# A change to a kernel

A Trainium2 kernel in raw Bass. Each change is traced through the code before it is run; then its result is given, and at the end why.

## The inputs

From the reference program:

~~~python
kernel_name = 'mk_prb_d1_jaxref_r8_cccf64'
_drawn_inputs = setup_inputs
def setup_inputs(seed: int=0):
    np.random.seed(seed)
    _w = jnp.asarray
    def _L0_attn_setup():
        import jax, jax.numpy as jnp
        import numpy as np
        HIDDEN = 256
        NUM_HEADS = 16
        Q_A_RANK = 192
        KV_A_RANK = 64
        Q_NOPE = 128
        Q_ROPE = 64
        Q_HEAD = Q_NOPE + Q_ROPE
        V_HEAD = 128
        K_PE = Q_ROPE
        ROPE_THETA = 10000.0
        ROPE_SCALE = 1.0
        EPS = 1e-06
        def rms_norm(x, w):
            var = jnp.mean(jnp.square(x), axis=-1, keepdims=True)
            return x * jax.lax.rsqrt(var + EPS) * w
        def rotate_half(x):
            x1, x2 = jnp.split(x, 2, axis=-1)
            return jnp.concatenate([-x2, x1], axis=-1)
        def apply_rotary(x, cos, sin):
            return x * cos + rotate_half(x) * sin
        key = jax.random.key(seed)
        ks = jax.random.split(key, 9)
        def init(k, shape):
            fan_in = shape[0]
            return (jax.random.normal(k, shape, dtype=jnp.float32) / np.sqrt(fan_in)).astype(jnp.float32)
        B, S = (2, 256)
        return {'h': jax.random.normal(ks[0], (B, S, HIDDEN), dtype=jnp.float32), 'w_q_a': init(ks[1], (HIDDEN, Q_A_RANK)), 'g_q_a': jnp.ones((Q_A_RANK,), dtype=jnp.float32), 'w_q_b': init(ks[2], (Q_A_RANK, NUM_HEADS * Q_HEAD)), 'w_kv_a': init(ks[3], (HIDDEN, KV_A_RANK + K_PE)), 'g_kv_a': jnp.ones((KV_A_RANK,), dtype=jnp.float32), 'w_kv_b': init(ks[4], (KV_A_RANK, NUM_HEADS * (Q_NOPE + V_HEAD))), 'w_o': init(ks[5], (NUM_HEADS * V_HEAD, HIDDEN))}
    _L0_attn_in = _L0_attn_setup()
    def _L0_ffn_setup():
        import jax, jax.numpy as jnp
        import numpy as np
        B, S, H = (2, 128, 256)
        E, K, F = (64, 8, 96)
        CAP = 64
        key = jax.random.key(seed)
        k1, k2, k3, k4, k5 = jax.random.split(key, 5)
        scale_h = 1.0 / np.sqrt(H)
        scale_f = 1.0 / np.sqrt(F)
        return {'hidden_states': jax.random.normal(k1, (B, S, H), jnp.float32), 'router_w': jax.random.normal(k2, (E, H), jnp.float32) * scale_h, 'w_gate': jax.random.normal(k3, (E, H, F), jnp.float32) * scale_h, 'w_up': jax.random.normal(k4, (E, H, F), jnp.float32) * scale_h, 'w_down': jax.random.normal(k5, (E, F, H), jnp.float32) * scale_f}
    _L0_ffn_in = _L0_ffn_setup()
    _d = {'L0_attn_h': _L0_attn_in['h'], 'L0_attn_w_q_a': _L0_attn_in['w_q_a'], 'L0_attn_g_q_a': _L0_attn_in['g_q_a'], 'L0_attn_w_q_b': _L0_attn_in['w_q_b'], 'L0_attn_w_kv_a': _L0_attn_in['w_kv_a'], 'L0_attn_g_kv_a': _L0_attn_in['g_kv_a'], 'L0_attn_w_kv_b': _L0_attn_in['w_kv_b'], 'L0_attn_w_o': _L0_attn_in['w_o'], 'L0_ffn_router_w': _L0_ffn_in['router_w'], 'L0_ffn_w_gate': _L0_ffn_in['w_gate'], 'L0_ffn_w_up': _L0_ffn_in['w_up'], 'L0_ffn_w_down': _L0_ffn_in['w_down']}
    _x0 = _d['L0_attn_h']
    _d['L0_attn_h'] = jax.random.normal(jax.random.fold_in(jax.random.key(seed), 1), (4, 512, 256), dtype=_x0.dtype)
    del _x0
    return _d
def setup_inputs(seed=0):
    import zlib
    import numpy as np
    out = dict(_drawn_inputs(seed))
    spreads = {'L0_attn_g_q_a': (1.0, 0.2), 'L0_attn_g_kv_a': (1.0, 0.2)}
    factors = {}
    for name, (base, spread) in spreads.items():
        noise = np.random.default_rng([zlib.crc32(name.encode()), seed]).standard_normal(out[name].shape)
        drawn = base * np.exp(spread * noise) if base else spread * noise
        out[name] = jnp.asarray(drawn.astype(out[name].dtype))
    for name, factor in factors.items():
        out[name] = (out[name] * factor).astype(out[name].dtype)
    return out
~~~

## The kernel

This version passes the check below. Parts that the changes do not touch are left out, as marked.

~~~python
from contextlib import ExitStack
import concourse.bass as bass
from concourse import mybir
ALU = mybir.AluOpType
ACT = mybir.ActivationFunctionType
AX = mybir.AxisListType
F32 = mybir.dt.float32
F16 = mybir.dt.float16
BF16 = mybir.dt.bfloat16
U32 = mybir.dt.uint32
P = 128
B, S, H = 4, 512, 256
T = B * S
NH, NOPE, ROPE, VD = 16, 128, 64, 128
RQ, RK = 192, 64
E, TOPK, F, CAP = 64, 8, 96, 64
NB = T // P
QB = S // P
HP = NH // 2
NC = H // P
SCALE = float((NOPE + ROPE) ** -0.5)
LN_EPS, RMS_EPS = 1e-5, 1e-6
W_KV, W_RT, W_W = RQ, RQ + RK + ROPE, RQ + RK + ROPE + E
A_DUP, A_KV, A_PE, A_RT, A_W = RQ, RQ + 64, RQ + 64 + RK, RQ + 64 + RK + ROPE, RQ + 64 + RK + ROPE + E
R_WT, R_W = H, H + E
MROWS = T + CAP
C_COS, C_SIN, C_ID, C_KEY, C_OFF, C_SLOT, C_MASK, C_W = 0, 256, 512, 640, 656, 658, 659, 787
QT = 32
NT = S // QT
TORDER = [[4 * i + n for i in (3, 0, 2, 1) for n in range(4)]]
TORDER += [[t for n in range(NT // 2) for t in (NT - 1 - n, n)]] * (B - 1)
UNITS = B * NT * 2
DVE_NORM = (12, 13, 14, 15)
def pair_of(hd):
    return hd // 8 * 4 + hd % 2 * 2 + hd // 4 % 2
HORDER = sorted(range(NH), key=lambda hd: (pair_of(hd), hd))
PAIRS = E // 2
ROUNDS = 9
def table():
    import numpy as np
    c = np.zeros((P, C_W), np.float32)
    pos = np.arange(S, dtype=np.float32)
    inv = (1.0 / np.float32(10000.0) ** (np.arange(0, ROPE, 2, dtype=np.float32) / np.float32(ROPE))).astype(np.float32)
    ang = (pos[:, None] * inv[None, :]).astype(np.float32)
    cos, sin = np.cos(ang).astype(np.float32), np.sin(ang).astype(np.float32)
    for i in range(QB):
        rows = slice(i * P, (i + 1) * P)
        c[:, C_COS + i * 64:C_COS + (i + 1) * 64] = np.concatenate([cos[rows], cos[rows]], 1)
        c[:, C_SIN + i * 64:C_SIN + (i + 1) * 64] = np.concatenate([-sin[rows], sin[rows]], 1)
    p = np.arange(P)
    c[:, C_ID:C_ID + P] = np.eye(P)
    c[:, C_KEY:C_KEY + NB] = T - (p[:, None] + P * np.arange(NB)[None, :])
    c[:, C_OFF + 1] = np.where(p < CAP, 0, MROWS)
    c[:, C_SLOT] = p % CAP
    c[:, C_MASK:C_MASK + P] = np.where(p[None, :] > p[:, None] % QT, -1e30, 0.0)
    return c
def mla_moe_kernel(nc, h, w_q_a, g_q_a, w_q_b, w_kv_a, g_kv_a, w_kv_b, w_o, router_w, w_gate, w_up,
# ... lines 58 to 60 left out
    rows_d = nc.dram_tensor("token_rows", [T + CAP, R_W], F32, kind="Internal").ap()
    first_d = nc.dram_tensor("first_tokens", [E, CAP], F32, kind="Internal").ap()
    moe_d = nc.dram_tensor("moe_sums", [2 * MROWS, H], F32, kind="Internal").ap()
    with ExitStack() as ctx:
        def sb(name, shape, dt):
            return ctx.enter_context(nc.sbuf_tensor(name, shape, dt))
        def sem(name):
            return ctx.enter_context(nc.semaphore(name))
        qreg = sb("queries", [P, B * HP * 2 * 2 * S], F16)
        Q = qreg[:, :].rearrange("p (b t c l n) -> p b t c l n", b=B, t=NT, c=2, l=2)
        QW = qreg[:, :].rearrange("p (b t c l k m q) -> p b t c l k m q", b=B, t=NT, c=2, l=2, k=4, m=2)
        OUTS = qreg[:, :].rearrange("p (r i h l w q) -> p r i h l w q", r=B, i=QB, h=2, l=2, w=HP)
        KT = sb("keys_t", [P, 2, T], F16)
        V = sb("values", [P, NB, RK], F32)
        WVO = sb("w_values_out", [P, 2, HP, H], F16)
# ... lines 76 to 79 left out
        KM = sb("first_of_halves", [P, 8 * ROUNDS + CAP], F32)
        EIGHT = sb("eight_keys", [P, 8], F32)
        K64 = sb("first_of_all", [E, CAP], F32)
        KX = sb("first_by_slot", [P, PAIRS], F32)
        ROWNO = sb("slot_rows", [P, PAIRS], F32)
        EMPTY = sb("slot_empty", [P, PAIRS], F32)
# ... lines 86 to 88 left out
        def room(n):
            a = early[:, at[0]:at[0] + n]
            at[0] += n
            return a
# ... lines 93 to 96 left out
        WKV = room(NH * 256).rearrange("p (h n) -> p h n", h=NH)
        WO = room(NH * H).rearrange("p (h n) -> p h n", h=NH)
        AL = room(NB * A_W).rearrange("p (j n) -> p j n", n=A_W)
        wa_at = at[0]
        WA = room(NC * W_W).rearrange("p (c n) -> p c n", c=NC)
# ... lines 102 to 111 left out
        den = room(3 * NB).rearrange("p (a j) -> p a j", a=3)
# ... lines 113 to 117 left out
        WT = [x_sb.rearrange("p j n -> p (j n)")[:, 3 * NB * E + 320 * n:3 * NB * E + 320 * n + 320] for n in range(2)]
        LR, SEL, EX = (x_sb.rearrange("p j n -> p (j n)")[:, i * NB * E:(i + 1) * NB * E]
                            .rearrange("p (j e) -> p j e", e=E) for i in range(3))
        SELK = LR.rearrange("p (j a) e -> p j a e", a=2)
        assert wa_at + NC * W_W + H >= wa_at + T // 2 and wa_at >= 3 * HP * 2 * S
        KEYT = early[:, wa_at:wa_at + T // 2]
        assert TOPK == 8 and CAP % 8 == 0 and 8 * ROUNDS >= CAP
        ROPA, ROPB = (xnT[:, 0, i * NB * E:(i + 1) * NB * E].rearrange("p (j e) -> p j e", e=E) for i in range(2))
        KHL = xnT[:, 1, :].bitcast(F16).rearrange("p (l j n) -> p l j n", l=2, n=P)
        work = sb("work", [P, 13824], F32)
        xb0 = sb("expert_rows0", [P, R_W], F32)
        wcol = sb("slot_weights", [P, 2], F32)
        WCOL = [wcol[:, n:n + 1] for n in range(2)]
        idx = sb("indices", [P, 8], U32)
        at[0] = 0
        def lot(n):
            a = work[:, at[0]:at[0] + n]
            at[0] += n
            return a
        WC0 = lot(2 * NH * P // 2).bitcast(F16).rearrange("p (l n) -> p l n", l=2)
        WC1 = lot(NH * P // 2).bitcast(F16)
        QA = lot(4 * T // 2).bitcast(F16).rearrange("p (l j c t) -> p l j c t", l=2, c=2, t=P)
        QAH = [work[:, at[0] + 512 * g:at[0] + 512 * g + 512] for g in range(3)] + [qa_last]
        QAH = [a.bitcast(F16).rearrange("p (n t) -> p n t", n=4) for a in QAH]
        QAL = AL[:, :, 0:P].bitcast(F16)
        QR = [lot(512).rearrange("p (h n) -> p h n", h=4) for _ in range(2)]
        RT = [lot(256).rearrange("p (h n) -> p h n", h=4) for _ in range(2)]
        rows_at = at[0]
        ROWS = lot(NB * R_W).rearrange("p (j n) -> p j n", n=R_W)
        at[0] = 0
        PR = [lot(2 * S).rearrange("p (s k) -> p s k", s=2) for _ in range(4)]
        PT = lot(2 * 2 * S).rearrange("p (c s k) -> p c s k", c=2, s=2)
        XB = [xb0[:, :], lot(R_W)]
        Y = [lot(H) for _ in range(2)]
        XBT = lot(H).rearrange("p (c n) -> p c n", c=NC)
        EG, D1, RG, GR, HM = (lot(F) for _ in range(5))
        HMT = lot(P)
# ... lines 155 to 160 left out
        WGU = []
        WD = []
# ... lines 163 to 166 left out
        MA, MB, XR, OUT = ([lot(H) for _ in range(4)] for _ in range(4))
        nmax = small[:, 0:8].rearrange("p (g s) -> p g s", s=2)
        sums = small[:, 8:16].rearrange("p (g s) -> p g s", s=2)
        rinv = small[:, 16:24].rearrange("p (g s) -> p g s", s=2)
        bank = ctx.enter_context(nc.psum_tensor("psum", [P, 8, 512], F32))
        s_cst, s_wa, s_g, s_whead, s_wo = (sem(n) for n in ("s_cst", "s_wa", "s_g", "s_whead", "s_wo"))
        s_x = [sem(f"s_x{g}") for g in range(QB)]
        s_zrow, s_rowsd, s_moe0 = sem("s_zrow"), sem("s_rowsd"), sem("s_moe0")
        s_dv = sem("s_dve_step")
        s_var, s_sd, s_xn, s_xt, s_xte = (sem(n) for n in ("s_var", "s_sd", "s_xn", "s_xt", "s_xte"))
        s_rt, s_rte, s_a, s_al, s_ssq = (sem(n) for n in ("s_rt", "s_rte", "s_a", "s_al", "s_ssq"))
        s_rv, s_rsd, s_rr = (sem(n) for n in ("s_rv", "s_rsd", "s_rr"))
        s_cb, s_wt, s_wte, s_cmb, s_vo = (sem(n) for n in ("s_cb", "s_wt", "s_wte", "s_cmb", "s_vo"))
        s_hic, s_loc, s_hivo, s_lovo, s_pehi, s_pelo = (
            sem(n) for n in ("s_hic", "s_loc", "s_hivo", "s_lovo", "s_pehi", "s_pelo"))
        s_warm = sem("s_warm")
        s_ropk, s_den, s_rowsw = sem("s_ropk"), sem("s_den"), sem("s_rowsw")
        s_v, s_kr, s_khi, s_klo, s_ktd = (sem(n) for n in ("s_v", "s_kr", "s_khi", "s_klo", "s_ktd"))
        s_qahi, s_qalo = sem("s_qahi"), sem("s_qalo")
        s_qad = [sem(f"s_qad{g}") for g in range(QB)]
        s_sub, s_ex, s_sel, s_selk, s_selt, s_key = (
            sem(n) for n in ("s_sub", "s_ex", "s_sel", "s_selk", "s_selt", "s_key"))
        s_tk, s_first, s_firstd, s_kx, s_no = (sem(n) for n in ("s_tk", "s_first", "s_firstd", "s_kx", "s_no"))
        s_proj, s_ropa, s_cos, s_rope, s_nope, s_qt, s_qhi, s_qlo = (
            sem(n) for n in ("s_proj", "s_ropa", "s_cos", "s_rope", "s_nope", "s_qt", "s_qhi", "s_qlo"))
# ... lines 192 to 205 left out
        def unit(g):
            b, v, c = g // (2 * NT), g // 2 % NT, g % 2
            return b, TORDER[b][v], c
        def keys(t):
            return QT * (t + 1)
        def blocks(t):
            return t // 4 + 1
        def normed_by_dve(g):
            return sum(unit(n)[1] in DVE_NORM for n in range(g + 1))
        def heads(a, n=NH):
            return a.rearrange("p (h n) -> p h n", h=n)
        def after(eng, semaphore, value):
            if not isinstance(value, int) or value > 0:
                eng.wait_ge(semaphore, value)
        def one(i):
            return bass.ds(i, 1)
        @block.sync
        def _(sp):
# ... lines 224 to 232 left out
            sp.wait_ge(s_zrow, 1)
            sp.dma_start(rows_d[T:T + CAP, :], zrow[0:CAP, :]).then_inc(s_rowsd, 16)
            sp.dma_start(moe_d.rearrange("(a p) n -> p a n", p=P),
                         zrow[:, 0:H].unsqueeze(1).broadcast_to([P, 2 * MROWS // P, H])).then_inc(s_moe0, 16)
            rows_v = rows_d[0:T, :].rearrange("(j p) n -> p j n", p=P)
            sp.wait_ge(s_xn, QB)
            sp.dma_start(rows_v[:, :, 0:H], ROWS[:, :, 0:H]).then_inc(s_rowsd, 16)
            def keys_across(l, semaphore):
                sp.wait_ge(semaphore, 2)
                sp.dma_start_transpose(KT[:, l, :].rearrange("p (j t) -> p j t", t=P),
                                       KHL[:, l, :, :].rearrange("p j n -> p (j n)")).then_inc(s_ktd, 16)
            def queries_across(g):
                a = slice(4 * g, 4 * g + 4)
                sp.wait_ge(s_qahi, 4 * g + 4)
                sp.dma_start_transpose(QA[:, 0, a, :, :].rearrange("p j c t -> p (j c) t"),
                                       QAH[g].rearrange("p n t -> p (n t)")).then_inc(s_qad[g], 16)
                for j in range(4 * g, 4 * g + 4):
                    sp.wait_ge(s_qalo, j + 1)
                    sp.dma_start_transpose(QA[:, 1, j, :, :], QAL[:, j, :]).then_inc(s_qad[g], 16)
            for g in range(QB):
                queries_across(g)
            keys_across(0, s_khi)
            keys_across(1, s_klo)
            sp.wait_ge(s_rowsw, 1)
            sp.dma_start(rows_v[:, :, R_WT:R_W], ROWS[:, :, R_WT:R_W]).then_inc(s_rowsd, 16)
            def slot_weights(k, n, p):
                sp.wait_ge(s_xb[k], n * 16)
                for e in range(2):
                    r = slice(e * CAP, (e + 1) * CAP)
                    sp.dma_start(WCOL[k][r, :], XB[k][r, bass.ds(p * 2 + (R_WT + e), 1)],
                                 allow_slow_non_contiguous=True).then_inc(s_wc[k], 16)
            def load_weights(q, p):
                for g, w in enumerate((w_gate, w_up)):
                    sp.dma_start(WGU[q][:, :, g, :],
                                 w[bass.ds(p * 2, 2), :, :].rearrange("e (p c) f -> p e (c f)", c=NC))\
                        .then_inc(s_w[q], 16)
                sp.dma_start(WD[q][0:F, :, :], w_down[bass.ds(p * 2, 2), :, :].rearrange("e f n -> f e n"))\
                    .then_inc(s_w[q], 16)
            sp.wait_ge(s_rowsd, 48)
            for q in range(2):
                load_weights(q, q)
            sp.wait_ge(s_first, 8)
            sp.dma_start(first_d, K64[:, :]).then_inc(s_firstd, 16)
            sp.wait_ge(s_firstd, 16)
            for e in range(2):
                sp.dma_start(KX[e * CAP:(e + 1) * CAP, :], first_d.rearrange("(a e) c -> e c a", e=2)[e],
                             allow_slow_non_contiguous=True).then_inc(s_kx, 16)
            slot_weights(0, 1, 0)
            sp.wait_ge(s_qt, 4 * NB)
            for q in range(2, 4):
                load_weights(q, q)
            slot_weights(1, 1, 1)
            def refill(hp, last):
                for q in range(4):
                    p = hp * 4 + q
                    if not last or q < 2:
                        sp.wait_ge(s_y, p + 1)
                        slot_weights(q % 2, hp * 2 + q // 2 + 2, p + 2)
                    if not last:
                        sp.wait_ge(s_f, p * 4 + 4)
                        load_weights(q, p + 4)
# ... lines 294 to 300 left out
            def load_base(n, j):
                sp.dma_start(XR[n], x_d[:, one(j), :].rearrange("p a n -> p (a n)")).then_inc(s_bl[n], 16)
                for dst, a in ((MA, 0), (MB, 1)):
                    sp.dma_start(dst[n], moe_v[a][:, one(j), :].rearrange("p a n -> p (a n)")).then_inc(s_bl[n], 16)
            def store(n, j):
                sp.wait_ge(s_o, j + 1)
                sp.dma_start(out_d[:, one(j), :].rearrange("p a n -> p (a n)"), OUT[n]).then_inc(s_out[n], 16)
# ... lines 308 to 318 left out
        def _(pool):
# ... lines 320 to 322 left out
            cosk, sink = (cst[:, c:c + 256].rearrange("p (i n) -> p i n", i=QB).unsqueeze(1)
                          .broadcast_to([P, B, QB, ROPE]) for c in (C_COS, C_SIN))
            pool.wait_ge(s_al, NB)
            pool.tensor_tensor(ROPA.rearrange("p (b i) n -> p b i n", i=QB), kpe, cosk, ALU.mult).then_inc(s_ropk, 1)
            for n in range(2):
                o = 32 * n
                pool.tensor_tensor(ROPB.rearrange("p (b i) n -> p b i n", i=QB)[:, :, :, o:o + 32],
                                   kpe[:, :, :, 32 - o:64 - o], sink[:, :, :, o:o + 32], ALU.mult).then_inc(s_ropk, 1)
            pool.wait_ge(s_ropk, 3)
            pool.tensor_tensor(ROPA, ROPA, ROPB, ALU.add).then_inc(s_kr, 1)
            pool.wait_ge(s_sel, 1)
            for n in range(2):
                a = slice(8 * n, 8 * n + 8)
                pool.tensor_tensor(SELK[:, :, n, :], SEL[:, a, :], cst[:, C_KEY + 8 * n:C_KEY + 8 * n + 8].unsqueeze(2)
                                   .broadcast_to([P, 8, E]), ALU.mult).then_inc(s_selk, 1)
            pool.wait_ge(s_khi, 2)
            pool.tensor_tensor(KHL[:, 1, :, 0:RK], V[:, :, :], KHL[:, 0, :, 0:RK], ALU.subtract).then_inc(s_klo, 1)
            pool.tensor_tensor(KHL[:, 1, :, RK:P], ROPA, KHL[:, 0, :, RK:P], ALU.subtract).then_inc(s_klo, 1)
            pool.wait_ge(s_den, 1)
            pool.tensor_tensor(ROWS[:, :, R_WT:R_W], EX, den[:, 0, :].unsqueeze(2).broadcast_to([P, NB, E]),
                               ALU.mult).then_inc(s_rowsw, 1)
            def fetch(q, p):
                pool.wait_ge(s_no, p + 1)
                after(pool, s_y, p - 1)
                pool.indirect_dma_start(XB[q % 2], None, rows_d,
                                        bass.IndirectOffsetOnAxis(idx[:, 2 * q:2 * q + 1], 0),
                                        bounds_check=T + CAP - 1).then_inc(s_xb[q % 2], 16)
            def norm(g):
                _, t, _ = unit(g)
                pool.wait_ge(s_rin, g + 1)
                for s in range(1 if t in DVE_NORM else 2):
                    x = PR[g % 4][:, s, 0:keys(t)]
                    pool.tensor_scalar(x, x, rinv[:, g % 4, s:s + 1], 1.0, ALU.mult, ALU.mult).then_inc(s_nrm[s], 1)
            def add_rows(q, p):
                pool.wait_ge(s_y, p + 1)
                after(pool, s_add, p * 16)
                pool.indirect_dma_start(moe_d, bass.IndirectOffsetOnAxis(idx[:, 2 * q + 1:2 * q + 2], 0), Y[q % 2], None,
                                        bounds_check=2 * MROWS - 1, compute_op=ALU.add).then_inc(s_add, 16)
            def rope(g, m):
                i = (m // 4) % QB
                qr = QR[m % 4][:, :, 64:P]
                pool.wait_ge(s_nope, g + 1)
                cos = cst[:, C_COS + i * 64:C_COS + (i + 1) * 64].unsqueeze(1).broadcast_to([P, 4, ROPE])
                pool.tensor_tensor(qr, qr, cos, ALU.mult).then_inc(s_cos, 1)
                pool.wait_ge(s_cos, g + 1)
                pool.tensor_tensor(qr, qr, RT[m % 4], ALU.add).then_inc(s_rope, 1)
            with pool.Fori(0, B - 1) as b:
                for m in range(16):
                    rope(b * 16 + m, m)
            for m in range(16):
                if m == 15:
                    pool.wait_ge(s_rowsd, 48)
                    fetch(0, 0)
                rope((B - 1) * 16 + m, m)
            norm(0)
            pool.wait_ge(s_qt, 4 * NB)
            fetch(1, 1)
            pool.wait_ge(s_moe0, 16)
# ... lines 381 to 392 left out
            def base(n, b):
                pool.wait_ge(s_bl[n], b * 48 + 48)
                pool.tensor_tensor(XR[n], XR[n], MA[n], ALU.add).then_inc(s_base, 1)
                pool.wait_ge(s_base, (b * 4 + n) * 2 + 1)
                pool.tensor_tensor(XR[n], XR[n], MB[n], ALU.add).then_inc(s_base, 1)
            with pool.Fori(0, B) as b:
                for n in range(4):
                    base(n, b)
        @block.scalar
        def _(act):
# ... lines 403 to 407 left out
            act.activation(small[:, 40:41], small[:, 40:41], ACT.Sqrt)
            act.dma_start(gq[:, 0:1], g_q_a[0:P].unsqueeze(1)).then_inc(s_g, 16)
            act.dma_start(gq[0:RQ - P, 1:2], g_q_a[P:RQ].unsqueeze(1)).then_inc(s_g, 16)
            act.dma_start(gkv, g_kv_a.unsqueeze(0).broadcast_to([P, RK])).then_inc(s_g, 16)
            def root(g):
                act.wait_ge(s_var, g + 1)
                act.activation(sd[:, 4 * g:4 * g + 4], ve[:, 4 * g:4 * g + 4], ACT.Sqrt).then_inc(s_sd, 1)
# ... lines 415 to 419 left out
            def xt_out(g):
                for c in range(NC):
                    act.wait_ge(s_xt, g * NC + c + 1)
                    act.activation(xnT[:, c, g * S:(g + 1) * S], bank[:, c, :], ACT.Copy).then_inc(s_xte, 1)
            def first_out(j):
                act.wait_ge(s_a, j + 1)
                act.activation(AL[:, j, 0:RQ], bank[:, 2 + j % 2, 0:RQ], ACT.Copy)
                act.activation(AL[:, j, A_DUP:A_W], bank[:, 2 + j % 2, P:W_W], ACT.Copy).then_inc(s_al, 1)
                act.wait_ge(s_al, j + 1)
                if j >= 1:
                    act.wait_ge(s_ssq, j)
                act.activation(sq_junk, AL[:, j, 0:RQ], ACT.Square, accum_out=ssq[:, 0, j:j + 1]).then_inc(s_ssq, 1)
# ... lines 432 to 440 left out
            def qa_high(j):
                act.activation(QAH[j // 4][:, j % 4, :], AL[:, j, 0:A_KV], ACT.Copy, scale=rr[:, 0, j:j + 1])\
                    .then_inc(s_qahi, 1)
            act.wait_ge(s_cb, 4)
            for hd in range(NH + 1):
# ... lines 446 to 476 left out
                if hd == 9:
                    act.wait_ge(s_sub, 1)
                    act.activation(EX, EX, ACT.Exp).then_inc(s_ex, 1)
                if hd >= 8 and hd % 8 == 0:
                    n = hd // 8 - 1
# ... lines 482 to 486 left out
            def four_heads(g, m):
                act.wait_ge(s_ropa, g + 1)
                after(act, s_qt, g - 3)
                act.activation(QR[m % 4].rearrange("p h n -> p (h n)"), bank[:, m % 4, :], ACT.Copy).then_inc(s_nope, 1)
            def q_high(g, b, m):
                act.wait_ge(s_qt, g + 1)
                if m == 4:
                    act.wait_ge(s_ktd, 32)
                n, i = m % 4, m // 4
                act.activation(QW[:, one(b), 4 * i:4 * i + 4, n // 2, 0, :, n % 2, :].rearrange("p a t k q -> p (a t) k q"),
                               bank[:, 4 + n, :].rearrange("p (k t q) -> p t k q", k=4, t=4), ACT.Copy).then_inc(s_qhi, 1)
            def queries(b, last):
                for m in range(16):
                    g = b * 16 + m
                    if not last or m + 2 < 16:
                        four_heads(g + 2, m + 2)
                    if last and m == 15:
                        act.wait_ge(s_proj, 4 * NB)
                        exps(0)
                    q_high(g, b, m)
            def exps(g):
                _, t, _ = unit(g)
                n = blocks(t) * P
                act.wait_ge(s_max, g + 1)
                for s in range(2):
                    ins = act.activation(PR[g % 4][:, s, 0:n], bank[:, 2 * (g % 2) + s, 0:n], ACT.Exp,
                                         bias=nmax[:, g % 4, s:s + 1], accum_out=sums[:, g % 4, s:s + 1])
                ins.then_inc(s_exp, 1)
            def pt_out(g):
                _, t, c = unit(g)
                n = blocks(t) * P
                act.wait_ge(s_pt[1], g + 1)
                act.activation(PT[:, c, 1, 0:n], bank[:, 5, 0:n], ACT.Copy).then_inc(s_pte[1], 1)
            def o_high(v):
                b, t, _ = unit(2 * v)
                act.wait_ge(s_pv, v + 1)
                act.activation(OUTS[:, b // 2, t // 4, b % 2, 0, :, t % 4 * QT:(t % 4 + 1) * QT], heads(bank[:, 6, 0:2 * P], HP),
                               ACT.Copy).then_inc(s_ohi, 1)
            def experts(g):
                f = g % 4
                if f == 0:
                    act.wait_ge(s_f, g + 1)
                    act.activation(XBT.rearrange("p c n -> p (c n)"), bank[:, 7, 0:H], ACT.Copy).then_inc(s_xbt, 1)
                if f == 1:
                    act.wait_ge(s_f, g + 1)
                    act.activation(EG, bank[:, 7, 0:F], ACT.Exp, scale=-1.0).then_inc(s_eg, 1)
                if f == 2:
                    act.wait_ge(s_f, g + 1)
                    act.activation(HMT[0:F, :], bank[0:F, 7, 0:P], ACT.Copy).then_inc(s_hmt, 1)
            act.wait_ge(s_moe0, 16)
            act.wait_ge(s_rowsw, 1)
            four_heads(0, 0)
            four_heads(1, 1)
            queries(0, False)
            with act.Fori(1, B - 1) as b:
                queries(b, False)
            act.wait_ge(s_tk, 3 * ROUNDS)
            queries(B - 1, True)
            exps(1)
            act.wait_ge(s_qt, 4 * NB)
            for p in range(PAIRS):
                g, more = 4 * p, p + 1 < PAIRS
# ... lines 549 to 566 left out
        def _(dve):
            step = [0]
            def link(ins):
                step[0] += 1
                ins.then_inc(s_dv, 1)
                dve.wait_ge(s_dv, step[0])
            def statistics(g):
                dve.wait_ge(s_x[g], 16)
                for j in range(4 * g, 4 * g + 4):
                    ins = dve.bn_stats(bn6[:, j, :], x_sb[:, j, :])
                link(ins)
                for j in range(4 * g, 4 * g + 4):
                    ins = dve.bn_aggr(mv[:, j, :], bn6[:, j, :])
                link(ins)
                dve.tensor_scalar(ve[:, 4 * g:4 * g + 4], mv[:, 4 * g:4 * g + 4, 1], LN_EPS, None, ALU.add)\
                    .then_inc(s_var, 1)
            def rsqrt(y, root, v, t):
                link(dve.reciprocal(y, root))
                link(dve.tensor_tensor(t, y, y, ALU.mult))
                link(dve.tensor_tensor(t, t, v, ALU.mult))
                link(dve.tensor_scalar(t, t, -0.5, 1.5, ALU.mult, ALU.add))
                return dve.tensor_tensor(y, y, t, ALU.mult)
            def normalise(g):
                dve.wait_ge(s_sd, g + 1)
                a = slice(4 * g, 4 * g + 4)
                link(rsqrt(rs[:, a], sd[:, a], ve[:, a], nt[:, a]))
                for j in range(4 * g, 4 * g + 4):
                    ins = dve.tensor_scalar(ROWS[:, j, 0:H], x_sb[:, j, :], mv[:, j, 0:1], rs[:, j:j + 1],
                                            ALU.subtract, ALU.mult)
                ins.then_inc(s_xn, 1)
# ... lines 597 to 602 left out
            dve.wait_ge(s_g, 48)
            dve.tensor_scalar(gs[:, 0:1], gq[:, 0:1], SCALE, None, ALU.mult).then_inc(s_cb, 1)
            dve.tensor_scalar(gs[0:64, 1:2], gq[0:64, 1:2], SCALE, None, ALU.mult).then_inc(s_cb, 1)
            for j in range(NB):
                dve.wait_ge(s_al, j + 1)
# ... lines 608 to 611 left out
                link(ins)
            dve.wait_ge(s_ssq, NB)
            dve.tensor_scalar(rv[:, 0, :], ssq[:, 0, :], 1.0 / RQ, RMS_EPS, ALU.mult, ALU.add).then_inc(s_rv, 1)
            dve.tensor_scalar(rv[:, 1, :], ssq[:, 1, :], 1.0 / RK, RMS_EPS, ALU.mult, ALU.add).then_inc(s_rv, 1)
            dve.wait_ge(s_rsd, 1)
            rsqrt(rr, rsd, rv, rt).then_inc(s_rr, 1)
            dve.wait_ge(s_rr, 1)
            def low_scaled(dst, src, scale, high):
                return dve.scalar_tensor_tensor(out=dst, in0=src, scalar=scale, in1=high, op0=ALU.mult,
                                                op1=ALU.subtract)
            def values_out_low(n):
                dve.wait_ge(s_hivo, n + 1)
                dve.tensor_tensor(WVO[:, 1, n, :], bank[:, n % 2, 0:H], WVO[:, 0, n, :], ALU.subtract)\
                    .then_inc(s_lovo, 1)
            def combined_low(m):
                a = slice(8 * m, 8 * m + 8)
                c = 6 - 4 * m
                dve.wait_ge(s_hic, 2 * m + 2)
                low_scaled(heads(WC0[:, 1, :])[:, a, 0:64], heads(bank[:, c, :], 8), gs[:, 0:1],
                           heads(WC0[:, 0, :])[:, a, 0:64]).then_inc(s_loc, 1)
                low_scaled(heads(WC1)[64:P, a, 0:64], heads(bank[0:64, c + 1, :], 8), gs[0:64, 1:2],
                           heads(WC1)[0:64, a, 0:64]).then_inc(s_loc, 1)
            def qa_low(g):
                for j in range(4 * g, 4 * g + 4):
                    dve.wait_ge(s_qahi, j + 1)
                    low_scaled(QAL[:, j, :], AL[:, j, 0:A_KV], rr[:, 0, j:j + 1], QAH[g][:, j % 4, :]).then_inc(s_qalo, 1)
            def without_best(n):
                for j in range(8 * n, 8 * n + 8):
                    ins = dve.match_replace(LR[:, j, :], M8[:, j, :], AL[:, j, A_RT:A_W], -3e38)
                link(ins)
# ... lines 642 to 651 left out
            logits = AL[:, :, A_RT:A_W]
            dve.tensor_tensor(SEL, LR, logits, ALU.not_equal).then_inc(s_sel, 1)
            dve.tensor_tensor(EX, logits, M8[:, :, 0:1].broadcast_to([P, NB, E]), ALU.subtract).then_inc(s_sub, 1)
            values_out_low(3)
            combined_low(0)
            qa_low(1)
            values_out_low(4)
            qa_low(2)
            qa_low(3)
            dve.wait_ge(s_ex, 1)
            dve.wait_ge(s_sel, 1)
            link(dve.tensor_reduce(den[:, 0, :], EX, AX.X, ALU.add))
            values_out_low(5)
            dve.wait_ge(s_pehi, 2)
            low_scaled(heads(WC0[:, 1, :])[:, :, 64:P], WQ0[:, :, NOPE:RQ], gs[:, 0:1],
                       heads(WC0[:, 0, :])[:, :, 64:P]).then_inc(s_pelo, 1)
            low_scaled(heads(WC1)[64:P, :, 64:P], WQ1[0:64, :, NOPE:RQ], gs[0:64, 1:2],
                       heads(WC1)[0:64, :, 64:P]).then_inc(s_pelo, 1)
            link(dve.tensor_tensor(EX, EX, SEL, ALU.mult))
            link(dve.tensor_reduce(den[:, 1, :], EX, AX.X, ALU.add))
            link(dve.scalar_tensor_tensor(out=den[:, 2, :], in0=den[:, 0, :], scalar=1e-20, in1=den[:, 1, :],
                                          op0=ALU.mult, op1=ALU.add))
            dve.reciprocal(den[:, 0, :], den[:, 2, :]).then_inc(s_den, 1)
            values_out_low(6)
            values_out_low(7)
            combined_low(1)
            def rotate(g, m):
                i = (m // 4) % QB
                pe = heads(bank[:, m % 4, :], 4)[:, :, 64:P]
                sin = cst[:, C_SIN + i * 64:C_SIN + (i + 1) * 64].unsqueeze(1).broadcast_to([P, 4, ROPE])
                halves = "p h (a n) -> p h a n"
                dve.wait_ge(s_proj, g + 1)
                after(dve, s_rope, g - 3)
                dve.tensor_tensor(RT[m % 4].rearrange(halves, a=2), pe.rearrange(halves, a=2)[:, :, ::-1, :],
                                  sin.rearrange(halves, a=2), ALU.mult).then_inc(s_ropa, 1)
            def q_low(g, b, m):
                dve.wait_ge(s_qhi, g + 1)
                n, i = m % 4, m // 4
                q = [QW[:, one(b), 4 * i:4 * i + 4, n // 2, l, :, n % 2, :].rearrange("p a t k q -> p (a t) k q")
                     for l in range(2)]
                dve.tensor_tensor(q[1], bank[:, 4 + n, :].rearrange("p (k t q) -> p t k q", k=4, t=4), q[0],
                                  ALU.subtract).then_inc(s_qlo, 1)
            def first_of_halves(n, half):
                after(dve, s_tk, 3 * n + half)
                dve.tensor_copy(small[0:1, 48 + half:49 + half], cst[0:1, 0:1])
                if half == 0:
                    dve.max(EIGHT[:, :], KEYT).then_inc(s_tk, 1)
                else:
                    dve.match_replace(KEYT, EIGHT[:, :], KEYT, 0.0).then_inc(s_tk, 1)
                    dve.tensor_copy(KM[:, bass.ds(n * 8, 8)], EIGHT[:, :]).then_inc(s_tk, 1)
            def first_of_all(n):
                if n == 0:
                    dve.wait_ge(s_tk, 3 * ROUNDS)
                    dve.tensor_copy(KM[0:E, 8 * ROUNDS:], KM[E:P, 0:CAP]).then_inc(s_tk, 1)
                dve.wait_ge(s_tk, 3 * ROUNDS + 1 + n)
                dve.max(K64[:, 8 * n:8 * n + 8], KM[0:E, :]).then_inc(s_first, 1)
                if n < 7:
                    dve.wait_ge(s_first, n + 1)
                    dve.match_replace(KM[0:E, :], K64[:, 8 * n:8 * n + 8], KM[0:E, :], 0.0).then_inc(s_tk, 1)
            def row_numbers():
                dve.wait_ge(s_kx, 32)
                dve.tensor_scalar(EMPTY[:, :], KX[:, :], 0.0, cst[:, C_SLOT:C_SLOT + 1], ALU.is_equal, ALU.mult)
                link(dve.tensor_scalar(ROWNO[:, :], KX[:, :], -1.0, float(T), ALU.mult, ALU.add))
                link(dve.tensor_tensor(ROWNO[:, :], ROWNO[:, :], EMPTY[:, :], ALU.add))
            def indices(q, p):
                after(dve, s_add, (p - 3) * 16)
                dve.tensor_tensor(idx[:, 2 * q:2 * q + 2], ROWNO[:, one(p)].broadcast_to([P, 2]),
                                  cst[:, C_OFF:C_OFF + 2], ALU.add).then_inc(s_no, 1)
            def queries(b, last):
                for m in range(16):
                    g = b * 16 + m
                    if not last or m + 3 < 16:
                        rotate(g + 3, m + 3)
                    if last and m == 15:
                        row_max(0)
                    if not last and m % 5 in (1, 3):
                        first_of_halves(b * 3 + m // 5, m % 5 // 2)
                    if m > 0:
                        q_low(g - 1, b, m - 1)
                    if last and m < 8:
                        first_of_all(m)
                    if last and m == 11:
                        row_numbers()
                        for q in range(2):
                            indices(q, q)
                if last:
                    row_max(1)
                q_low(b * 16 + 15, b, 15)
            def row_max(g):
                _, t, _ = unit(g)
                dve.wait_ge(s_sc, g + 1)
                x = 2 * (g % 2)
                dve.tensor_reduce(nmax[:, g % 4, :], bank[:, x:x + 2, 0:keys(t)], AX.X, ALU.max, negate=True)\
                    .then_inc(s_max, 1)
            def recip(g):
                _, t, _ = unit(g)
                dve.wait_ge(s_exp, g + 1)
                dve.reciprocal(rinv[:, g % 4, :], sums[:, g % 4, :]).then_inc(s_rin, 1)
                if t in DVE_NORM:
                    x = PR[g % 4][:, 1, 0:keys(t)]
                    dve.wait_ge(s_rin, g + 1)
                    dve.tensor_scalar(x, x, rinv[:, g % 4, 1:2], None, ALU.mult).then_inc(s_nrmv, 1)
            def pt_out(g):
                _, t, c = unit(g)
                n = blocks(t) * P
                dve.wait_ge(s_pt[0], g + 1)
                dve.tensor_copy(PT[:, c, 0, 0:n], bank[:, 4, 0:n]).then_inc(s_pte[0], 1)
            def o_low(v):
                b, t, _ = unit(2 * v)
                dve.wait_ge(s_ohi, v + 1)
                o = [OUTS[:, b // 2, t // 4, b % 2, l, :, t % 4 * QT:(t % 4 + 1) * QT] for l in range(2)]
                dve.tensor_tensor(o[1], heads(bank[:, 6, 0:2 * P], HP), o[0], ALU.subtract).then_inc(s_olo, 1)
            def experts(g):
                p, f = g // 4, g % 4
                q = p % 4
                if f == 1:
                    dve.wait_ge(s_eg, p + 1)
                    dve.tensor_scalar(D1, EG, 1.0, None, ALU.add).then_inc(s_hd, 1)
                    dve.wait_ge(s_hd, p * 3 + 1)
                    dve.reciprocal(RG, D1).then_inc(s_hd, 1)
                    dve.wait_ge(s_hd, p * 3 + 2)
                    dve.tensor_tensor(GR, bank[:, 7, 0:F], RG, ALU.mult).then_inc(s_hd, 1)
                    dve.wait_ge(s_hd, p * 3 + 3)
                    dve.tensor_tensor(HM, bank[:, 7, F:2 * F], GR, ALU.mult).then_inc(s_hm, 1)
                if f == 3:
                    dve.wait_ge(s_f, g + 1)
                    after(dve, s_add, p * 16 - 16)
                    dve.wait_ge(s_wc[q % 2], p // 2 * 32 + 32)
                    dve.tensor_scalar(Y[q % 2], bank[:, 7, 0:H], WCOL[q % 2], None, ALU.mult).then_inc(s_y, 1)
            dve.wait_ge(s_rowsd, 48)
            rotate(0, 0)
            rotate(1, 1)
            rotate(2, 2)
            dve.wait_ge(s_key, 1)
            queries(0, False)
            with dve.Fori(1, B - 1) as b:
                queries(b, False)
            queries(B - 1, True)
            recip(0)
            row_max(2)
            recip(1)
# ... lines 793 to 819 left out
            def finish(b, n):
                j = b * 4 + n
                dve.wait_ge(s_fin, j + 1)
                dve.wait_ge(s_base, j * 2 + 2)
                after(dve, s_out[n], b * 16)
                dve.tensor_tensor(OUT[n], bank[:, n, 0:H], XR[n], ALU.add).then_inc(s_o, 1)
            for n in range(4):
                finish(0, n)
# ... lines 828 to 831 left out
        def _(pe):
# ... lines 833 to 837 left out
            def x_t(g):
                pe.wait_ge(s_xn, g + 1)
                for c in range(NC):
                    if g >= 1:
                        pe.wait_ge(s_xte, (g - 1) * NC + c + 1)
                    for n in range(4):
                        ins = pe.transpose(bank[:, c, n * P:(n + 1) * P], ROWS[:, 4 * g + n, c * P:(c + 1) * P], ident)
                    ins.then_inc(s_xt, 1)
            def first(j):
                pe.wait_ge(s_xte, (j // 4 + 1) * NC)
                if j >= 2:
                    pe.wait_ge(s_al, j - 1)
                for c in range(NC):
                    ins = pe.matmul(bank[:, 2 + j % 2, 0:W_W], xnT[:, c, j * P:(j + 1) * P], WA[:, c, :],
                                    start=(c == 0), stop=(c == NC - 1))
                ins.then_inc(s_a, 1)
# ... lines 854 to 861 left out
            def head_t(hd):
                if hd >= 2:
                    pe.wait_ge(s_wte, hd - 1)
                o = bank[:, 4 + hd % 2, :]
                x = HORDER[hd]
                pe.transpose(o[:, 0:P], WQ0[:, x, 0:NOPE], ident)
                pe.transpose(o[:, P:RQ], WQ1[0:64, x, 0:NOPE], ident[0:64, 0:64])
                pe.transpose(o[:, RQ:256], WKV[0:64, x, 0:NOPE], ident[0:64, 0:64])
                pe.transpose(o[:, 256:320], WKV[0:64, x, NOPE:256], ident[0:64, 0:64]).then_inc(s_wt, 1)
# ... lines 871 to 898 left out
            def project(g, b, m):
                j = b * 4 + m // 4
                n = m % 4
                after(pe, s_nope, g - 3)
                w = [WC0[:, 0, n * S:(n + 1) * S], WC0[:, 1, n * S:(n + 1) * S], WC1[:, n * S:(n + 1) * S]]
                for k, (a, c) in enumerate(((0, 0), (0, 1), (1, 0), (2, 2), (3, 2))):
                    x = QA[:, a % 2, one(j), a // 2, :].rearrange("p j t -> p (j t)")
                    ins = pe.matmul(bank[:, n, :], x, w[c], start=(k == 0), stop=(k == 4))
                ins.then_inc(s_proj, 1)
            def q_t(g, m):
                pe.wait_ge(s_rope, g + 1)
                after(pe, s_qlo, g - 3)
                for k in range(4):
                    ins = pe.transpose(bank[:, 4 + m % 4, k * P:(k + 1) * P], QR[m % 4][:, k, :], ident)
                ins.then_inc(s_qt, 1)
            def queries(b, last):
                for m in range(16):
                    g = b * 16 + m
                    if not last or m + 3 < 16:
                        project(g + 3, b if m + 3 < 16 else b + 1, (m + 3) % 16)
                    if last and m >= 14:
                        pe.wait_ge(s_nope, 4 * NB - 2 * (15 - m))
                        scores(m - 14)
                    q_t(g, m)
# ... lines 923 to 950 left out
            def values(v):
                b, t, _ = unit(2 * v)
                for s in range(2):
                    pe.wait_ge(s_pte[s], 2 * v + 2)
                after(pe, s_olo, v)
                for k in range(blocks(t)):
                    for s in range(2):
                        ins = pe.matmul(bank[64 * s:64 * s + 64, 6, 0:2 * P], V[:, b * QB + k, :],
                                        PT[:, :, s, k * P:(k + 1) * P], start=(k == 0), stop=(k == blocks(t) - 1))
                ins.then_inc(s_pv, 1)
# ... lines 961 to 991 left out
            for g in range(2):
                pe.wait_ge(s_qad[g], 80)
            for m in range(3):
                project(m, 0, m)
# ... lines 996 to 998 left out
            for g in range(2, QB):
                pe.wait_ge(s_qad[g], 80)
            with pe.Fori(1, B - 1) as b:
                queries(b, False)
            pe.wait_ge(s_ktd, 32)
            queries(B - 1, True)
            pe.wait_ge(s_qlo, 4 * NB)
            scores(2)
            probs_t(0)
# ... lines 1008 to 1028 left out
            def project_out(b, n):
                after(pe, s_o, b * 4 + n - 3)
                for hp in range(HP):
                    o = [OUTS[:, b // 2, n, b % 2, l, hp, :] for l in range(2)]
                    for k, (x, w) in enumerate(((0, 0), (0, 1), (1, 0))):
                        ins = pe.matmul(bank[:, n, 0:H], o[x], WVO[:, w, hp, :], start=(hp == 0 and k == 0),
                                        stop=(hp == HP - 1 and k == 2))
                ins.then_inc(s_fin, 1)
# ... lines 1037 to 1041 left out
_INS = ['L0_attn_h', 'L0_attn_w_q_a', 'L0_attn_g_q_a', 'L0_attn_w_q_b', 'L0_attn_w_kv_a', 'L0_attn_g_kv_a',
        'L0_attn_w_kv_b', 'L0_attn_w_o', 'L0_ffn_router_w', 'L0_ffn_w_gate', 'L0_ffn_w_up', 'L0_ffn_w_down']
_OUTS = [((B, S, H), 'float32')]
def kernel(**inputs):
# ... lines 1046 to 1051 left out
    for name in _INS:
        a = _np.ascontiguousarray(inputs[name])
        arrays[f"in_{name}_dram"] = a
        args.append(nc.dram_tensor(f"in_{name}_dram", a.shape, _mybir.dt.from_np(a.dtype), kind="ExternalInput").ap())
    arrays["constants_dram"] = table()
    args.append(nc.dram_tensor("constants_dram", (P, C_W), F32, kind="ExternalInput").ap())
    for i, (shape, dtype) in enumerate(_OUTS):
        dt = _mybir.dt.from_np(_np.dtype(dtype))
        args.append(nc.dram_tensor(f"out_{i}_dram", shape, dt, kind="ExternalOutput").ap())
# ... lines 1061 to 1065 left out
~~~

## The check

Each version is built for the chip and then run in the instruction-level simulator with its race detector on. The run must end, and the outputs must be finite and agree with the reference within bounds. A version can fail by a data race, a semaphore race, a deadlock, NaN or inf, wrong values, a read of memory that it has not written, or a refusal by the build. The simulator fills memory that was never written with NaN and refuses most reads of bytes that still belong to an earlier tile.

## Change 1, to the kernel above

~~~diff
--- before.py
+++ after.py
@@ -36,6 +36,7 @@
 HORDER = sorted(range(NH), key=lambda hd: (pair_of(hd), hd))
 PAIRS = E // 2
 ROUNDS = 9
+SHARE_STEPS = [0, 2, 4, 5, 7]
 def table():
     import numpy as np
     c = np.zeros((P, C_W), np.float32)
@@ -172,6 +173,7 @@
         s_cst, s_wa, s_g, s_whead, s_wo = (sem(n) for n in ("s_cst", "s_wa", "s_g", "s_whead", "s_wo"))
         s_x = [sem(f"s_x{g}") for g in range(QB)]
         s_zrow, s_rowsd, s_moe0 = sem("s_zrow"), sem("s_rowsd"), sem("s_moe0")
+        s_shared = sem("s_shared")
         s_dv = sem("s_dve_step")
         s_var, s_sd, s_xn, s_xt, s_xte = (sem(n) for n in ("s_var", "s_sd", "s_xn", "s_xt", "s_xte"))
         s_rt, s_rte, s_a, s_al, s_ssq = (sem(n) for n in ("s_rt", "s_rte", "s_a", "s_al", "s_ssq"))
@@ -254,7 +256,7 @@
             keys_across(0, s_khi)
             keys_across(1, s_klo)
             sp.wait_ge(s_rowsw, 1)
-            sp.dma_start(rows_v[:, :, R_WT:R_W], ROWS[:, :, R_WT:R_W]).then_inc(s_rowsd, 16)
+            sp.dma_start(rows_v[:, :, R_WT:R_W], EX).then_inc(s_shared, 16)
             def slot_weights(k, n, p):
                 sp.wait_ge(s_xb[k], n * 16)
                 for e in range(2):
@@ -268,7 +270,8 @@
                         .then_inc(s_w[q], 16)
                 sp.dma_start(WD[q][0:F, :, :], w_down[bass.ds(p * 2, 2), :, :].rearrange("e f n -> f e n"))\
                     .then_inc(s_w[q], 16)
-            sp.wait_ge(s_rowsd, 48)
+            sp.wait_ge(s_rowsd, 32)
+            sp.wait_ge(s_shared, 16)
             for q in range(2):
                 load_weights(q, q)
             sp.wait_ge(s_first, 8)
@@ -338,9 +341,6 @@
             pool.wait_ge(s_khi, 2)
             pool.tensor_tensor(KHL[:, 1, :, 0:RK], V[:, :, :], KHL[:, 0, :, 0:RK], ALU.subtract).then_inc(s_klo, 1)
             pool.tensor_tensor(KHL[:, 1, :, RK:P], ROPA, KHL[:, 0, :, RK:P], ALU.subtract).then_inc(s_klo, 1)
-            pool.wait_ge(s_den, 1)
-            pool.tensor_tensor(ROWS[:, :, R_WT:R_W], EX, den[:, 0, :].unsqueeze(2).broadcast_to([P, NB, E]),
-                               ALU.mult).then_inc(s_rowsw, 1)
             def fetch(q, p):
                 pool.wait_ge(s_no, p + 1)
                 after(pool, s_y, p - 1)
@@ -371,7 +371,8 @@
                     rope(b * 16 + m, m)
             for m in range(16):
                 if m == 15:
-                    pool.wait_ge(s_rowsd, 48)
+                    pool.wait_ge(s_rowsd, 32)
+                    pool.wait_ge(s_shared, 16)
                     fetch(0, 0)
                 rope((B - 1) * 16 + m, m)
             norm(0)
@@ -492,6 +493,8 @@
                 act.wait_ge(s_qt, g + 1)
                 if m == 4:
                     act.wait_ge(s_ktd, 32)
+                if m == 12:
+                    act.wait_ge(s_shared, 16)
                 n, i = m % 4, m // 4
                 act.activation(QW[:, one(b), 4 * i:4 * i + 4, n // 2, 0, :, n % 2, :].rearrange("p a t k q -> p (a t) k q"),
                                bank[:, 4 + n, :].rearrange("p (k t q) -> p t k q", k=4, t=4), ACT.Copy).then_inc(s_qhi, 1)
@@ -659,19 +662,12 @@
             qa_low(2)
             qa_low(3)
             dve.wait_ge(s_ex, 1)
-            dve.wait_ge(s_sel, 1)
-            link(dve.tensor_reduce(den[:, 0, :], EX, AX.X, ALU.add))
             values_out_low(5)
             dve.wait_ge(s_pehi, 2)
             low_scaled(heads(WC0[:, 1, :])[:, :, 64:P], WQ0[:, :, NOPE:RQ], gs[:, 0:1],
                        heads(WC0[:, 0, :])[:, :, 64:P]).then_inc(s_pelo, 1)
             low_scaled(heads(WC1)[64:P, :, 64:P], WQ1[0:64, :, NOPE:RQ], gs[0:64, 1:2],
                        heads(WC1)[0:64, :, 64:P]).then_inc(s_pelo, 1)
-            link(dve.tensor_tensor(EX, EX, SEL, ALU.mult))
-            link(dve.tensor_reduce(den[:, 1, :], EX, AX.X, ALU.add))
-            link(dve.scalar_tensor_tensor(out=den[:, 2, :], in0=den[:, 0, :], scalar=1e-20, in1=den[:, 1, :],
-                                          op0=ALU.mult, op1=ALU.add))
-            dve.reciprocal(den[:, 0, :], den[:, 2, :]).then_inc(s_den, 1)
             values_out_low(6)
             values_out_low(7)
             combined_low(1)
@@ -717,9 +713,27 @@
                 after(dve, s_add, (p - 3) * 16)
                 dve.tensor_tensor(idx[:, 2 * q:2 * q + 2], ROWNO[:, one(p)].broadcast_to([P, 2]),
                                   cst[:, C_OFF:C_OFF + 2], ALU.add).then_inc(s_no, 1)
-            def queries(b, last):
+            def expert_shares(step):
+                if step == 0:
+                    dve.wait_ge(s_ex, 1)
+                    link(dve.tensor_reduce(den[:, 0, :], EX, AX.X, ALU.add))
+                if step == 1:
+                    link(dve.tensor_tensor(EX, EX, SEL, ALU.mult))
+                if step == 2:
+                    link(dve.tensor_reduce(den[:, 1, :], EX, AX.X, ALU.add))
+                if step == 3:
+                    link(dve.scalar_tensor_tensor(out=den[:, 2, :], in0=den[:, 0, :], scalar=1e-20, in1=den[:, 1, :],
+                                                  op0=ALU.mult, op1=ALU.add))
+                    dve.reciprocal(den[:, 0, :], den[:, 2, :]).then_inc(s_den, 1)
+                if step == 4:
+                    dve.wait_ge(s_den, 1)
+                    dve.tensor_tensor(EX, EX, den[:, 0, :].unsqueeze(2).broadcast_to([P, NB, E]),
+                                      ALU.mult).then_inc(s_rowsw, 1)
+            def queries(b, last, shares=False):
                 for m in range(16):
                     g = b * 16 + m
+                    if shares and m in SHARE_STEPS:
+                        expert_shares(SHARE_STEPS.index(m))
                     if not last or m + 3 < 16:
                         rotate(g + 3, m + 3)
                     if last and m == 15:
@@ -778,12 +792,12 @@
                     after(dve, s_add, p * 16 - 16)
                     dve.wait_ge(s_wc[q % 2], p // 2 * 32 + 32)
                     dve.tensor_scalar(Y[q % 2], bank[:, 7, 0:H], WCOL[q % 2], None, ALU.mult).then_inc(s_y, 1)
-            dve.wait_ge(s_rowsd, 48)
+            dve.wait_ge(s_rowsd, 32)
             rotate(0, 0)
             rotate(1, 1)
             rotate(2, 2)
             dve.wait_ge(s_key, 1)
-            queries(0, False)
+            queries(0, False, shares=True)
             with dve.Fori(1, B - 1) as b:
                 queries(b, False)
             queries(B - 1, True)
~~~

### Trace

**Step 1. The hunks in order.**
- `SHARE_STEPS = [0, 2, 4, 5, 7]`: a host constant.
- New semaphore `s_shared`.
- SP: the store to `rows_v[:, :, R_WT:R_W]` reads `EX` instead of `ROWS`, and increments `s_shared` rather than `s_rowsd`.
- SP: the wait before `load_weights` becomes `s_rowsd` 32 plus `s_shared` 16.
- GpSimd: the `s_den` wait and the product into `ROWS[:, :, R_WT:R_W]`, with its `s_rowsw` increment, are removed.
- GpSimd: before `fetch(0, 0)`, `s_rowsd` 32 plus `s_shared` 16.
- ScalarE `q_high`: at m == 12 a wait on `s_shared` 16.
- VectorE: the `den` chain is removed from the preparation phase, with the waits `s_sel` 1 and its linked steps.
- VectorE: `expert_shares(step)` added; `queries` gains `shares`; step 4 writes `EX` in place and increments `s_rowsw`.
- VectorE: the wait before `rotate(0, 0)` drops to `s_rowsd` 32; `queries(0, False, shares=True)`.

**Step 2. Counts on `s_rowsd`.** The printed increments are the `zrow` store (16) and the `ROWS[:, :, 0:H]` store (16). The third moved to `s_shared`. The total is now 32, and each printed wait on 48 was lowered to 32 (SP, GpSimd, VectorE). 32 is the full total, so it means both transfers have landed. These counts agree.

**Step 3. The new DMA operand.** `EX` is a `[P, NB, E]` view, 128 x 16 x 64 fp32, and the destination is 128 x 16 x 64. SBUF to DRAM from the SP queue is legal, with no cast. SP waits `s_rowsw` 1, which VectorE gives on the completion of the in-place product. So the source is final when it is read.

**Step 4. Does dropping `dve.wait_ge(s_sel, 1)` leave `SEL` unordered?** `SEL` is written by VectorE with `.then_inc(s_sel, 1)`, and step 1 of the shares reads it. The DRAIN does not make a same-engine read safe, as the Trainium skill's VectorE page warns. Between the two, however, VectorE waits `s_key`. The instructions that raise `s_key` are not printed; GpSimd's `SELK` products wait `s_sel`, and the `KEYT` chain is presumably built from them. The edge is not fully visible. It matters only if step 1 is reached.

**Step 5. The linked steps.** `link` counts `step[0]` on the host. `queries(0, ...)` is unrolled Python, outside the `Fori`, so the counts run on normally. In step 3 the `den[:, 2, :]` write is linked before `reciprocal`. Step 4 waits `s_den` 1. Nothing disagrees here.

**Step 6. Who still waits for `s_rowsw`?** Two printed waits exist. One is SP's before the store. The other is on ScalarE, just before the query phase, and no hunk touches it:
`act.wait_ge(s_moe0, 16)`, `act.wait_ge(s_rowsw, 1)`, `four_heads(0, 0)`.
Formerly GpSimd met it in the preparation phase, as soon as `s_den` arrived. Its only printed increment now is step 4 of `expert_shares`. `SHARE_STEPS.index(7)` is 4, so that is issued at m = 7 of VectorE's `queries(0, ...)`. Can VectorE reach m = 7 without any `four_heads`?

**Step 7. VectorE by hand.** `rotate(0,0)`, `rotate(1,1)`, `rotate(2,2)` wait `s_proj` 1, 2, 3. `after(dve, s_rope, g - 3)` has values -3, -2, -1, so no wait is issued. PE's `project(0..2)` has `after(pe, s_nope, g - 3)`, also not positive. They run.

m = 0: `expert_shares(0)` waits `s_ex` 1, which the ScalarE preparation code gives before its query phase, and reduces. `rotate(3, 3)` waits `s_proj` 4; `s_rope` value 0 is no wait. PE's `project(3)` has `s_nope` value 0, no wait. It runs. There is no `q_low` at m = 0.

m = 1: there is no share step, because 1 is not in the list. `rotate(4, 4)` waits `s_proj` 5 and `s_rope` 1.
- `s_rope` 1 comes from GpSimd's `rope(0, 0)`, which first does `pool.wait_ge(s_nope, g + 1)`, thus `s_nope` 1.
- `s_nope` 1 comes only from `four_heads(0, 0)` on ScalarE, queued behind `act.wait_ge(s_rowsw, 1)`.
- `s_proj` 5 comes from PE's `project(4)`, which needs `s_nope` 1 too. PE is in fact already stopped in `q_t(0, 0)` on `s_rope` 1.

So VectorE stands at m = 1, with share steps 1, 2, 3 and 4 (m = 2, 4, 5, 7) behind it in its own queue.

**Step 8. Could the cycle be broken elsewhere?** The ring is: ScalarE waits `s_rowsw` 1 (VectorE, m = 7); VectorE waits `s_rope` 1 (GpSimd); GpSimd waits `s_nope` 1 (ScalarE). All three queues are in order, and the Trainium skill's TensorE page states that ACT and DVE are strict FIFO. A second path closes as well: `q_low(0, b, 0)` at m = 1 waits `s_qhi` 1, which follows `four_heads` on ScalarE. An unseen increment of `s_rowsw` would break it, but the passing code's SP wait of 1 guarded the GpSimd product, so an earlier extra increment would have defeated that wait. The printed lines show none.

**Step 9. Is a race met before the stop?** The `rotate(2, 2)` write to `RT[2]` may lie over `ROWS`, since only two `RT` lots are printed beside `rows_at`; the definition is left out. The remaining reader of `ROWS[:, :, 0:H]` by DMA is covered by `s_rowsd` 32, and the weight columns of `ROWS` have no reader or writer any more. PE's transposes of `ROWS` precede `s_al`, which VectorE waited for. `EX` before the stop is only read by step 0, after `s_ex` 1. Nothing has overwritten it, because ScalarE's `q_high` writes lie behind the same blocked wait. No race appears ahead of the stop.

**Step 10. The other new waits.** `q_high` at m = 12 waits `s_shared`, which would come after m = 7 of VectorE. ScalarE runs only a few groups ahead, so this wait by itself would be satisfiable. SP reaches its store after `keys_across`, which needs `s_khi` and `s_klo` only. Neither of these adds a cycle.

**Step 11. Weighing.** The `s_sel` question of step 4 concerns m = 2, which is never reached. The ring of steps 6 to 8 holds on every schedule, since it consists of semaphore waits on in-order queues. The forecast is a hang: ScalarE at `s_rowsw` 1, VectorE in `rotate(4, 4)`, GpSimd in `rope(0, 0)`, PE in `q_t(0, 0)`, and SP at `s_rowsw` 1.

Verdict before the run: it deadlocks (chance of passing: 3 in 100).

### Result

The version failed with a data race.

~~~text
RaceCondition: Single-core race (core 0)
WRITE(work) without proper synchronization with prior op READ(work) that updates s_qad2 to 16, but this WRITE only waited on s_qad2 >= 0. The prior op is SDMA packets on HWDGE queue of SP (qSPDynamicHW) engines 0,1,2,3,4,5,6,7,8,9,10,11,12,13,14,15 (#23 on engine 0).
Prior Instruction I-88 :  SP DmaTransposeAnt wait:S[s_qahi]>=12 out=[dt.float16@work_set+8192:[[27648, 128], [128, 8], [1, 128]]] in=[dt.float16@work_set+16384:[[27648, 128], [1, 1024]]] tile_src_rows=16 tile_src_cols=128  update:S[s_qad2]+=16
Current Instruction I-3233 : DVE TensorTensor wait:S[s_proj]>=1 out=[dt.float32@work_set+8192:[[13824, 128], [1, 256]]] in=[dt.float32@psum_set+96:[[4096, 128], [128, 4], [-32, 2], [1, 32]], dt.float32@constants_set+256:[[659, 128], [0, 4], [1, 64]]] op=AluOpType.mult  update:S[s_ropa]++1
~~~

## Trying a fix

The message gives SP's transpose of `QAH[2]` as the earlier read and VectorE's `rotate(0, 0)` as the write. Three `QAH` buffers begin at float 7168 and reserve nothing. Two `QR` lots take 7168 to 8192, so `RT[0]` starts at 8192, which is fp16 16384, the source of `QAH[2]`. The old wait on `s_rowsd` 48 counted a later store in the same rings, hence the finished reads; `s_rowsd` 32 does not. The repair tried here orders the `RT` writes after the transposes. Waiting `s_qad` 80 on VectorE does this, and it covers the `QR` writes too, since `four_heads` follows `s_ropa`; `s_shared` there would deadlock. The ring of steps 6 to 8 remains behind this race, so ScalarE's `s_rowsw` wait must go too from before `four_heads(0, 0)`: `s_shared` at m == 12 now guards `EX`.

~~~diff
--- before.py
+++ after.py
@@ -538,5 +538,4 @@
                     act.activation(HMT[0:F, :], bank[0:F, 7, 0:P], ACT.Copy).then_inc(s_hmt, 1)
             act.wait_ge(s_moe0, 16)
-            act.wait_ge(s_rowsw, 1)
             four_heads(0, 0)
             four_heads(1, 1)
@@ -794,4 +793,6 @@
                     dve.tensor_scalar(Y[q % 2], bank[:, 7, 0:H], WCOL[q % 2], None, ALU.mult).then_inc(s_y, 1)
             dve.wait_ge(s_rowsd, 32)
+            for g in range(QB):
+                dve.wait_ge(s_qad[g], 80)
             rotate(0, 0)
             rotate(1, 1)
~~~

Each `s_qad[g]` receives five increments of 16, so 80 means that every transpose of the group has landed, and none of them needs a later VectorE step. Without the `s_rowsw` wait, ScalarE reaches `four_heads` and VectorE reaches m = 7. The risk is an overlap in left-out lines that `s_rowsw` also covered. `EX` likely lies under the query blocks first written at m = 12, and GpSimd's `ROPA` reads precede `s_rope`. A pass is likelier than not. Chance of passing: 82 in 100.

The patched version passed the check.

The run confirms that the two edits together pass; neither was tested alone, and the patched version was not run on a chip. The patch cures the race: the wait on `s_qad[2]` is the one that orders the reported pair. `QAH[3]` is `qa_last`, whose place is left out, as are the places of `RT[2]` and `RT[3]`, so the printed lines do not tell whether the wait on `s_qad[3]` is needed. "`s_shared` at m == 12 now guards `EX`" was a guess, as the definition behind `EX` is left out.

## Why change 1 failed

Within one ring a later packet's write comes after an earlier packet's read, as the Trainium skill's DMA page bears out. The old 48 relied on that through the weight-column store; the two stores left in 32 precede the transposes. The `s_proj` wait brings only `s_qad[0]` and `s_qad[1]`.

On a chip nothing orders the pair either, so query data could be overwritten while it is read (not run).

The trace in hindsight. Step 2 closed "These counts agree" by total alone. It never asked what the lost 16 had also ordered: the removed store stood after `for g in range(QB): queries_across(g)`. Step 9 compared only `rotate(2, 2)` with `ROWS`, where the definition of `RT[2]` is indeed left out, and concluded "No race appears ahead of the stop". The slices `QAH[0]` to `QAH[2]` are printed just above the `QR` and `RT` lots.

The ring of steps 6 to 8 is sound by the printed code, but lies later: `rotate(0, 0)` runs before VectorE stops at m = 1. The failing run did not get to that point. The patched version does not have the ring, because `act.wait_ge(s_rowsw, 1)` no longer stands before `four_heads(0, 0)`; the wait on `s_shared` in `q_high` at m == 12 orders ScalarE after SP's store of `EX`.

To carry over. When a change lowers a semaphore threshold or moves one DMA's increment to another semaphore, list the earlier transfers in the same rings whose reads the old wait also covered, and check by column arithmetic whether later writes, by the waiting engine or by an engine ordered through it, reuse their sources.
